# A change to a kernel

A Trainium2 kernel in raw Bass. Each change is traced through the code before it is run; then its result is given, and at the end why.

## The inputs

From the reference program:

~~~python
kernel_name = 'mk_flamingo_gated_d1_seqx_r4_e9f7d0'
~~~

The reference program's inputs, by name, type and shape:

~~~text
x: float32 [4, 512, 256]
ctx_1024: float32 [4, 512, 256]
mask_Bx1xSxS2_ik1: int32 [4, 1, 512, 512]
g_xattn: float32 [1]
g_ffn: float32 [1]
L0_xattn_adj: float32 [512, 512]
L0_xattn_Wq: float32 [256, 256]
L0_xattn_bq: float32 [256]
L0_xattn_Wk: float32 [256, 256]
L0_xattn_bk: float32 [256]
L0_xattn_Wv: float32 [256, 256]
L0_xattn_bv: float32 [256]
L0_xattn_Wo: float32 [256, 256]
L0_xattn_bo: float32 [256]
L0_ffn_gate_w: float32 [8, 256]
L0_ffn_w1: float32 [8, 256, 1024]
L0_ffn_b1: float32 [8, 1024]
L0_ffn_w2: float32 [8, 1024, 256]
L0_ffn_b2: float32 [8, 256]
~~~

## The kernel

This version passes the check below. Parts that the changes do not touch are left out, as marked.

~~~python
from contextlib import ExitStack
import concourse.bass as bass
from concourse import mybir
ALU = mybir.AluOpType
ACT = mybir.ActivationFunctionType
AX = mybir.AxisListType
F32 = mybir.dt.float32
BF16 = mybir.dt.bfloat16
I32 = mybir.dt.int32
ds = bass.ds
P = 128
EPS = 1e-5
SHUT = -1e30
BIG = 3e38
K_PARTS = (3, 3, 2)
PAIRS = sum(K_PARTS)
def build(nc, x, ctx_in, mask, g_xattn, g_ffn, adj, Wq, bq, Wk, bk, Wv, bv, Wo, bo,
          gate_w, w1, b1, w2, b2, out):
    B, S, E = x.shape
    X, _, DFF = w1.shape
    D = P // PAIRS
    H = E // D
    QT = S // P
    EC = E // P
    FC = DFF // P
    TOK = B * S
    NT = TOK // P
    SLOTS = NT + X - 1
    SLOTS_R = SLOTS + SLOTS % 2
    HG = 4
    NG = H // HG
    QH = 2
    GROUPS = QH * NG
    QPG = QT // QH
    TPG = QPG * HG
    TILES = GROUPS * TPG
    HALF = S // QH
    VW = 32
    assert (D, H, E, S) == (16, 16, 256, 512)
    NB = 6
    NS = 3
    NTB = 2
    LT = 4
    LE = 4
    LP = LE + 1
    LO = LP + QT
    LAG = LO + 1
    DVE_COPIES = (1, 4)
    def dve_copies(n):
        return n // 8 * len(DVE_COPIES) + sum(1 for i in range(n % 8) if i in DVE_COPIES)
    def act_copies(n):
        return n - dve_copies(n)
    def before(n, bufs):
        t = n % TILES
        if t >= bufs:
            return n - bufs
        if n < TILES:
            return None
        return n - t - 1 - (TILES - 1 - t) % bufs
    SETUP = 6
    NEXT = 8
    TAIL_A = [(13, "heads", 0), (14, "heads", 1), (17, "turn", 0), (18, "turn", 1), (21, "out", 0),
              (22, "out", 1), (30, "normed", 0), (31, "normed", 1), (35, "gate", (0, 1)), (41, "rank", 0)]
    USES = sorted([(10, "values", 0), (11, "values", 1)] + TAIL_A
# ... lines 65 to 69 left out
    LAST_USES = [u for u in USES if not u[1].startswith("next")]
    NEXT_USES = [(k, w, a) for k, w, a in USES if w.startswith("next")]
    ACT_AT, VE_AT, ACT_QK_AT, VE_QK_AT = 0, 1, 0, 2
    ROW_STEPS = {26: 0, 27: 1, 56: 2, 57: 3}
    SHIFT_STEP, EXP_STEP, PICK_STEP = 36, 35, 38
    STATS_STEP, NORM_STEP = 15, 20
    assert min(USES)[0] >= LAG and max(USES)[0] + 3 < LAG + TILES
    PER = len(USES)
    LAST_SHIFT = len(LAST_USES) - PER
    assert PER % 2 == 0 and len(NEXT_USES) == NEXT
    def at_step(uses, n):
        return [(i, w, a) for i, (k, w, a) in enumerate(uses) if k == n]
    def ready(b, i):
        return b * PER + (SETUP + NEXT + i + 1)
    def free(b, i):
        return b * (PER // 2) + (SETUP + NEXT + i) // 2
    with ExitStack() as st:
        def sb(name, shape, dt=F32):
            return st.enter_context(nc.sbuf_tensor(name, shape, dt))
        def sem(name):
            return st.enter_context(nc.semaphore(name))
# ... lines 91 to 113 left out
        mv = sb("mv", [P, QT, 2])
        rstd = sb("rstd", [P, QT])
        early = prob[:].rearrange("p n s -> p (n s)")
        zrow = early[0:1, 0:2 * E]
        gate_r = early[0:X, 2 * E:3 * E]
        rowsm = early[0:X * FC + 2 * EC, 3 * E:3 * E + P]
        colsm = sb("colsm", [P, X * FC + 4])
        gateT = sb("gateT", [P, EC, X])
        bvb = sb("bvb", [P, E])
# ... lines 123 to 125 left out
        logit = sb("logit", [P, QT, X])
        b1c = colsm[:, 0:X * FC]
        bqc = colsm[:, X * FC:X * FC + EC]
        bkc = colsm[:, X * FC + EC:X * FC + 2 * EC]
        rows = sb("rows", [P, 2, 2 * E])
# ... lines 131 to 135 left out
        hT = adjm[:].rearrange("p t s -> p (t s)").rearrange("p (u c t) -> p u c t", u=2, c=FC)
        xgT = xT[:].rearrange("p k (u t) -> p u k t", u=4)[:, 0:2]
# ... lines 138 to 142 left out
        rstd2 = sb("rstd2", [P, 2])
        ids = sb("ids", [P, B + 1, QT], I32)
        pair = sb("pair", [P, QT, 2], I32)
        posi = sb("posi", [P, QT], I32)
        empty = sb("empty", [P, TOK * X // P, 2], I32)
        slots = sb("slots", [P, SLOTS_R, 2], I32)
        eid = sb("eid", [P, SLOTS_R], I32)
        base_i = sb("base_i", [P, SLOTS_R], I32)
        gidx = sb("gidx", [P, 2], I32)
        sidx = sb("sidx", [P, 2], I32)
        ltri = sb("ltri", [P, P], BF16)
        ones = sb("ones", [P, P], BF16)
        onehot = sb("onehot", [P, QT, X], BF16)
# ... lines 156 to 161 left out
        dead = sb("dead", [P, B + 1])
        iot = sb("iot", [P, SLOTS_R], I32)
        key, place = (sb(n, [P, QT, X]) for n in ("key", "place"))
        mx, sm, em, km, wt, posf = (sb(n, [P, QT]) for n in ("mx", "sm", "em", "km", "wt", "posf"))
# ... lines 166 to 169 left out
        bank = [st.enter_context(nc.psum_tensor(f"bank{i}", [P, 512], F32)) for i in range(8)]
        sc_bank, tr_bank, pv_bank, sp_bank = bank[0:NS], bank[NS:NS + NTB], bank[5], bank[6:8]
        part_d = nc.dram_tensor("part_d", [2, 2, 3, D, H, S], BF16, kind="Internal").ap()
        rows_d = nc.dram_tensor("rows_d", [TOK + 1, 2 * E], F32, kind="Internal").ap()
        slot_d = nc.dram_tensor("slot_d", [X * TOK + P, 2], I32, kind="Internal").ap()
        x_v = x.rearrange("b (t p) e -> b p t e", p=P)
        c_v = ctx_in.rearrange("b (t p) e -> b p t e", p=P)
# ... lines 177 to 181 left out
        (s_wraw, s_small, s_bcast, s_x, s_ctx, s_mask, s_const, s_m, s_stat, s_mv, s_rstd,
         s_xn, s_p0, s_rest, s_p1, s_parts, s_stack, s_adjm, s_penal, s_v, s_score,
         s_xT, s_masked, s_exp, s_trans, s_cact, s_cdve, s_pv, s_osb, s_tg, s_vinit, s_first) = [
            sem(n) for n in (
                "wraw", "small", "bcast", "x", "ctx", "mask", "const", "m", "stat", "mv",
                "rstd", "xn", "p0", "rest", "p1", "parts", "stack", "adjm", "penal", "v",
                "score", "xT", "masked", "exp", "trans", "cact", "cdve", "pv", "osb", "tg", "vinit", "first")]
        s_waited = [sem("waited0"), sem("waited1")]
        s_partd, s_adj, t_x, t_out = ([sem(f"{n}{k}") for k in range(2)]
                                      for n in ("partd", "adj", "t_xres", "t_out"))
        r_fill, f_free = sem("r_fill"), sem("f_free")
        s_eps, t_eps, s_half = sem("eps"), sem("t_eps"), sem("half")
        s_md = [sem("md0"), sem("md1")]
        (t_rinv, t_attn, t_atT, t_x1, t_stat, t_mv, t_rstd, t_row, t_x2T, t_rowfree, r_dve, t_ones) = [
            sem("t_" + n) for n in (
                "rinv", "attn", "atT", "x1", "stat", "mv", "rstd", "row", "x2T", "rowfree", "r_dve", "ones")]
        (r_exp, r_sub, r_oh, r_pair, r_scat, r_free, r_ids, r_init, r_eid, r_w2,
         r_b2, r_mx, r_st, r_wt) = [sem("r_" + n) for n in (
             "exp", "sub", "oh", "pair", "scat", "free", "ids", "init", "eid",
             "w2", "b2", "mx", "st", "wt")]
        r_slots = [sem("r_slots0"), sem("r_slots1")]
        (f_xt, f_xgT, f_h, f_hT, f_y, f_tmp, f_out, f_gi, f_si) = [
            sem("f_" + n) for n in ("xt", "xgT", "h", "hT", "y", "tmp", "out", "gi", "si")]
        f_w1 = [sem("f_w1_0"), sem("f_w1_1")]
        f_row = [sem("f_row0"), sem("f_row1")]
        f_sc = [sem("f_sc0"), sem("f_sc1")]
        block = st.enter_context(nc.Block())
        def wait_apart(eng, s, value):
            eng.wait_ge(s, value)
            eng.sem_inc(s_waited[eng is nc.vector], 1)
        STACKED = 16 * 2 * len(K_PARTS)
        def tile_of(n):
            g, r = divmod(n % TILES, TPG)
            qh, hg = divmod(g, NG)
            q2, j = divmod(r, HG)
            return g, qh * QPG + q2, q2, hg * HG + j, j
        @block.sync
        def _(sp):
# ... lines 220 to 222 left out
            sp.dma_start(cin[:], c_v[0]).then_inc(s_ctx, 16)
            sp.dma_start(rowsm[0:X * FC, :], b1.rearrange("x (c p) -> (x c) p", p=P)).then_inc(s_small, 16)
            sp.dma_start(rowsm[X * FC:X * FC + EC, :], bq.rearrange("(c p) -> c p", p=P)).then_inc(s_small, 16)
            sp.dma_start(rowsm[X * FC + EC:X * FC + 2 * EC, :], bk.rearrange("(c p) -> c p", p=P)).then_inc(s_small, 16)
            sp.dma_start(gate_r, gate_w).then_inc(s_small, 16)
            sp.dma_start(maski[:], m_v[0]).then_inc(s_mask, 16)
            def load_adj(q0, q1):
                sp.dma_start(adjm[:, q0:q1], adj_v[:, q0:q1]).then_inc(s_adj[q0 > 0], 16)
# ... lines 231 to 236 left out
            def part_out(b, par, m, t):
                sp.wait_ge(s_parts, b * 4 + (2 * m + t + 1))
                for a in range(3):
                    sp.dma_start(part_d[par, t, a, :, m * (H // EC):(m + 1) * (H // EC)].rearrange(
                        "o d h s -> (o h) d s"), parts[:, t, m, a]).then_inc(s_partd[t], 16)
            def stack_in(par, t, h0, h1, done):
                at = 0
                for part, n in enumerate(K_PARTS):
                    if t == 0:
                        src = part_d[par, t, part, :, h0:h1].rearrange(
                            "o d h s -> o d (h s)").to_broadcast([n, D, (h1 - h0) * S])
                    else:
                        src = part_d[par, t, 0:n, :, h0:h1].rearrange("o a d h s -> (o a) d (h s)")
                    sp.dma_start(stack[D * at:D * (at + n), par, t, h0:h1].rearrange(
                        "p o h s -> p (o h s)"), src).then_inc(done, 16)
                    at += n
            def stack_parts(b, par):
                for m in range(EC):
                    for t in range(2):
                        part_out(b, par, m, t)
                for t in range(2):
                    sp.wait_ge(s_partd[t], b * 96 + 96)
                    stack_in(par, t, 0, H, s_stack)
            for m in range(EC):
                for t in range(2):
                    part_out(0, ds(0, 1), m, t)
                for t in range(2):
                    sp.wait_ge(s_partd[t], 48 * (m + 1))
                    stack_in(ds(0, 1), t, m * H // EC, (m + 1) * H // EC, (s_first, s_stack)[m])
            def load_xres(t, u):
                sp.dma_start(xres[:, u], xt_v[ds(t, 1)].rearrange("b p e -> p (b e)")).then_inc(t_x[u], 16)
            def tail_pair(b, t, k, nxt):
                for u in range(2):
                    sp.wait_ge(t_x1, b * 4 + k + u + 1)
                    if nxt is not None:
                        load_xres(nxt + u, u)
                for u in range(2):
                    sp.wait_ge(t_row, b * 4 + k + u + 1)
                    sp.dma_start(rows_d[ds((t + u) * P, P), :], rows[:, u]).then_inc(t_out[u], 16)
                for u in range(2):
                    sp.wait_ge(t_out[u], b * 32 + (8 * k + 16))
                    sp.wait_ge(t_x2T, b * 4 + k + u + 1)
                    sp.sem_inc(t_rowfree, 1)
            for u in range(2):
                load_xres(NT - 2 + u, u)
            with sp.Fori(0, B - 1) as b:
                sp.wait_ge(s_p0, b * 4 + 4)
                sp.dma_start(xin[:], x_v[ds(b + 1, 1)].rearrange("b p t e -> p (b t) e")).then_inc(s_x, 16)
                sp.dma_start(cin[:], c_v[ds(b + 1, 1)].rearrange("b p t e -> p (b t) e")).then_inc(s_ctx, 16)
                sp.wait_ge(s_adjm, b * QT + QT)
                sp.dma_start(maski[:], m_v[ds(b + 1, 1)].rearrange("b p t e -> p (b t) e")).then_inc(s_mask, 16)
                tail_pair(b, (b * QT + (NT - 2)) % NT, 0, b * QT)
                sp.wait_ge(s_masked, b * TILES + TILES // 2)
# ... lines 290 to 294 left out
            def load_w2(e):
                sp.dma_start(w2s[:, e], w2[e].rearrange("(c p) f -> p c f", p=P)).then_inc(r_w2, 16)
            last = B - 1
            tail_pair(last, last * QT - 2, 0, last * QT)
            sp.wait_ge(s_score, last * TILES)
            for e in range(X // 2):
                load_w2(e)
            tail_pair(last, last * QT, 2, last * QT + 2)
            sp.wait_ge(s_adjm, B * QT)
            sp.dma_start(b2b, b2.rearrange("(o x) e -> o (x e)", o=1).to_broadcast([P, X * E]).rearrange(
                "p (x e) -> p x e", x=X)).then_inc(r_b2, 16)
            sp.wait_ge(s_score, B * TILES)
            for e in range(X // 2, X):
                load_w2(e)
            tail_pair(B, NT - 2, 0, None)
            sp.wait_ge(r_eid, 1)
            def load_slots(s, u):
                at = sp.value_load(base_i[0:1, ds(s, 1)], min_val=0, max_val=X * TOK)
                sp.dma_start(slots[:, ds(s, 1), :].rearrange("p s a -> p (s a)"),
                             slot_d[ds(at, P), :]).then_inc(r_slots[u], 16)
            def load_w1(s, u):
                e = sp.value_load(eid[0:1, ds(s, 1)], min_val=0, max_val=X - 1)
                sp.dma_start(w1s[:, u], w1_v[ds(e, 1)].rearrange("x p k f -> p (x k) f")).then_inc(f_w1[u], 16)
            sp.wait_ge(r_free, B + 2)
            for u in range(2):
                load_slots(u, u)
            for u in range(2):
                load_w1(u, u)
            with sp.Fori(0, (SLOTS - 3) // 2) as i:
                for u in range(2):
                    sp.wait_ge(f_h, i * (2 * FC) + FC * (u + 1))
                    load_slots(i * 2 + (u + 2), u)
                    load_w1(i * 2 + (u + 2), u)
            sp.wait_ge(f_h, FC * (SLOTS - 2))
            load_slots(SLOTS - 1, 0)
            load_w1(SLOTS - 1, 0)
            for u in range(2):
                sp.wait_ge(f_sc[u], 16 * ((SLOTS + 1 - u) // 2))
        @block.gpsimd
        def _(po):
# ... lines 335 to 348 left out
            def numbers(dst, width, step, base):
                nonlocal n
                po.wait_ge(s_const, n)
                po.iota(iot[:, 0:width], pattern=[[step, width]], base=base,
                        channel_multiplier=0).then_inc(s_const, 1)
                po.wait_ge(s_const, n + 1)
                po.tensor_copy(dst, iot[:, 0:width]).then_inc(s_const, 1)
                n += 2
# ... lines 357 to 366 left out
            po.memset(logit[:], 0.0).then_inc(t_ones, 1)
            po.memset(empty[:, :, 0], TOK).then_inc(r_init, 1)
            po.memset(empty[:, :, 1], 0).then_inc(r_init, 1)
            po.memset(zrow, 0.0).then_inc(r_init, 1)
            po.wait_ge(r_init, 3)
            po.dma_start(slot_d[0:X * TOK].rearrange("(p s) a -> p s a", p=P), empty[:]).then_inc(r_fill, 16)
            po.dma_start(slot_d[X * TOK:], empty[:, 0]).then_inc(r_fill, 16)
            po.dma_start(rows_d[TOK:TOK + 1, :], zrow).then_inc(r_fill, 16)
            def masks(b, q0, q1):
                wait_apart(po, s_adj[q0 > 0], b * 16 + 16)
                for qt in range(q0, q1):
                    mf = maski[:, qt].bitcast(F32)
                    po.tensor_scalar(mf, maski[:, qt], 0.0, SHUT, ALU.is_equal, ALU.mult).then_inc(s_penal, 1)
                    po.wait_ge(s_penal, b * QT + qt + 1)
                    po.tensor_tensor(adjm[:, qt], mf, adjm[:, qt], ALU.add).then_inc(s_adjm, 1)
            def norm(b):
                wait_apart(po, s_mv, b * QT + QT)
                po.tensor_scalar(mv[:, :, 1], mv[:, :, 1], EPS, None, ALU.add).then_inc(s_eps, 1)
                po.wait_ge(s_eps, b + 1)
                po.tensor_tensor(rstd[:], mv[:, :, 1], minus_half[:], ALU.pow).then_inc(s_rstd, 1)
            def split(b, i, t, m, nxt):
                k = 2 * m + t + 1
                wait_apart(po, s_md[i % 2], free(b, i) + 1)
                po.tensor_copy(parts[:, t, m, 1], rest[:]).then_inc(s_p1, 1)
                po.wait_ge(s_p1, nxt * 4 + k)
                po.tensor_tensor(parts[:, t, m, 2], rest[:], parts[:, t, m, 1], ALU.subtract).then_inc(s_parts, 1)
            def splits(b, uses, nxt):
                for i, what, k in uses:
                    if what in ("next q", "next k"):
                        split(b, i, int(what == "next k"), k, nxt)
# ... lines 397 to 401 left out
            def tail_rstd(b, k):
                for u in range(2):
                    wait_apart(po, t_mv, b * 4 + k + u + 1)
                    po.tensor_scalar(mv2[:, u, 1:2], mv2[:, u, 1:2], EPS, None, ALU.add).then_inc(t_eps, 1)
                    po.wait_ge(t_eps, b * 4 + k + u + 1)
                    po.tensor_tensor(rstd2[:, u:u + 1], mv2[:, u, 1:2], minus_half[:, 0:1],
                                     ALU.pow).then_inc(t_rstd, 1)
            def to_slots(b):
                po.tensor_copy(pair[:, :, 0], ids[:, ds(b, 1), :].rearrange("p b t -> p (b t)")).then_inc(r_ids, 1)
                po.wait_ge(r_ids, b + 1)
                po.wait_ge(r_wt, b + 1)
                wait_apart(po, r_pair, b + 1)
                for t in range(QT):
                    po.indirect_dma_start(slot_d, bass.IndirectOffsetOnAxis(ap=posi[:, t:t + 1], axis=0),
                                          pair[:, t], None, bounds_check=X * TOK - 1,
                                          oob_is_err=False).then_inc(r_scat, 16)
                po.wait_ge(r_scat, b * (16 * QT) + 16 * QT)
                po.sem_inc(r_free, 1)
            po.wait_ge(r_fill, 48)
            with po.Fori(0, B - 1) as b:
                norm(b + 1)
                tail_rstd(b, 0)
# ... lines 424 to 431 left out
            tail_rstd(B - 1, 2)
            tail_rstd(B, 0)
            to_slots(B)
            def gather(s, i, u):
                po.wait_ge(r_slots[u], i * 16 + 16)
                po.tensor_copy(gidx[:, u:u + 1], slots[:, ds(s, 1), 0]).then_inc(f_gi, 1)
                wait_apart(po, f_gi, s + 1)
                po.indirect_dma_start(rows[:, u], None, rows_d,
                                      bass.IndirectOffsetOnAxis(ap=gidx[:, u:u + 1], axis=0)
                                      ).then_inc(f_row[u], 16)
            def scatter(s, u):
                po.tensor_copy(sidx[:, u:u + 1], slots[:, ds(s, 1), 0]).then_inc(f_si, 1)
                wait_apart(po, f_si, s + 1)
                po.indirect_dma_start(out_v, bass.IndirectOffsetOnAxis(ap=sidx[:, u:u + 1], axis=0),
                                      orow[:, u], None, bounds_check=TOK - 1,
                                      oob_is_err=False).then_inc(f_sc[u], 16)
            def scattered(i, u):
                po.wait_ge(f_sc[u], i * 16 + 16)
                po.sem_inc(f_free, 1)
            for u in range(2):
                gather(u, 0, u)
            with po.Fori(0, (SLOTS - 3) // 2) as i:
                for u in range(2):
                    po.wait_ge(f_out, i * 2 + u + 1)
                    gather(i * 2 + (u + 2), i + 1, u)
                    scatter(i * 2 + u, u)
                    scattered(i, u)
            for s in range(SLOTS - 3, SLOTS):
                po.wait_ge(f_out, s + 1)
                if s + 2 < SLOTS:
                    gather(s + 2, s // 2 + 1, s % 2)
                scatter(s, s % 2)
                scattered(s // 2, s % 2)
        @block.tensor
        def _(pe):
            def bank_free(b, i):
                k = SETUP + NEXT + i
                if not isinstance(b, int) or b > 0 or k >= 2:
                    pe.wait_ge(s_md[k % 2], free(b, i))
                return sp_bank[k % 2]
# ... lines 472 to 489 left out
            def turn_in(b, i, src, k):
                o = bank_free(b, i)
                for t in range(QT):
                    mm = pe.transpose(o[:, t * P:(t + 1) * P], src[:, t, k * P:(k + 1) * P], ident[:])
                mm.then_inc(s_m, 1)
            def project(b, i, w, src, m, k):
                o = bank_free(b, i) if k == 0 else sp_bank[i % 2]
                mm = pe.matmul(o[:], wT[:, w, k, m * P:(m + 1) * P], src[:, k],
                               start=k == 0, stop=k == EC - 1)
                if k == EC - 1:
                    mm.then_inc(s_m, 1)
# ... lines 501 to 517 left out
            def next_rest(b, i, what, k):
                if what == "next q":
                    project(b, i, 0, xT, k, 1)
                if what == "next k":
                    project(b, i, 1, cT, k, 1)
            def values(b, i, h):
                o = bank_free(b, i)
                for t in range(2):
                    for k in range(EC):
                        mm = pe.matmul(o[:, t * E:(t + 1) * E], cT[:, k, (2 * h + t) * P:(2 * h + t + 1) * P],
                                       wT[:, 2, k], start=k == 0, stop=k == EC - 1)
                mm.then_inc(s_m, 1)
            def tail_use(b, i, what, k):
                if what == "rank":
                    pe.wait_ge(r_oh, b + 1)
                    o = bank_free(b, i)
                    for t in range(QT):
                        pe.matmul(o[:, QT * X:(QT + 1) * X], ones[:], onehot[:, t], start=t == 0,
                                  stop=t == QT - 1)
                    pe.matmul(o[:, 0:QT * X], ltri[:], onehot[:].rearrange("p t x -> p (t x)"), start=True,
                              stop=False)
                    for t in range(QT - 1):
                        for t2 in range(t + 1, QT):
                            mm = pe.matmul(o[:, t2 * X:(t2 + 1) * X], ones[:], onehot[:, t], start=False,
                                           stop=t == QT - 2)
                    mm.then_inc(s_m, 1)
                    return
                if what == "gate":
                    pe.wait_ge(t_x2T, b * 4 + k[-1] + 1)
                    o = bank_free(b, i)
                    for j, kk in enumerate(k):
                        for c in range(EC):
                            mm = pe.matmul(o[:, j * X:(j + 1) * X], x2T[:, kk % 2, c], gateT[:, c],
                                           start=c == 0, stop=c == EC - 1)
                    mm.then_inc(s_m, 1)
                    return
                u = k % 2
                if what == "heads":
                    o = bank_free(b, i)
                    for a in range(NG):
                        mm = pe.transpose(o[:, a * P:(a + 1) * P], o_sb[:, a, int(k < 2), u * P:(u + 1) * P],
                                          ident[:])
                if what == "turn":
                    pe.wait_ge(t_attn, b * 4 + k + 1)
                    o = bank_free(b, i)
                    for c in range(EC):
                        mm = pe.transpose(o[:, c * P:(c + 1) * P], attn[:, u, c * P:(c + 1) * P], ident[:])
                if what == "out":
                    pe.wait_ge(t_atT, b * 4 + k + 1)
                    o = bank_free(b, i)
                    for c in range(EC):
                        mm = pe.matmul(o[:, 0:E], atT[:, u, c], wT[:, 3, c], start=c == 0, stop=c == EC - 1)
                if what == "normed":
                    pe.wait_ge(t_row, b * 4 + k + 1)
                    o = bank_free(b, i)
                    for c in range(EC):
                        mm = pe.transpose(o[:, c * P:(c + 1) * P], rows[:, u, E + c * P:E + (c + 1) * P],
                                          ident[:])
                mm.then_inc(s_m, 1)
            def scores(b, par, n):
                g, qt, q2, h, j = tile_of(n)
                m = n % TILES % NS
                if before(n, NS) is not None:
                    pe.wait_ge(s_masked, b * TILES + (before(n, NS) + 1))
                q = stack[:, par, 0, h, qt * P:(qt + 1) * P].rearrange("p o q -> p (o q)")
                k = stack[:, par, 1, h, :].rearrange("p o q -> p (o q)")
                pe.matmul(sc_bank[m][:], q, k, start=True, stop=True).then_inc(s_score, 1)
            def transposes(b, n):
                pe.wait_ge(s_exp, b * TILES + n + 1)
                if n >= NTB:
                    if (n - NTB) % 8 in DVE_COPIES:
                        pe.wait_ge(s_cdve, b * dve_copies(TILES) + dve_copies(n - NTB + 1))
                    else:
                        pe.wait_ge(s_cact, b * act_copies(TILES) + act_copies(n - NTB + 1))
                for c in range(QT):
                    mm = pe.transpose(tr_bank[n % NTB][:, c * P:(c + 1) * P], prob[:, n % TILES % NB, c * P:(c + 1) * P],
                                      ident[:])
                mm.then_inc(s_trans, 1)
            def weigh(b, g, c):
                if c == 0:
                    pe.wait_ge(s_cact, b * act_copies(TILES) + act_copies(TPG * (g + 1)))
                    pe.wait_ge(s_cdve, b * dve_copies(TILES) + dve_copies(TPG * (g + 1)))
                    pe.wait_ge(s_osb, b * GROUPS + (g + 2))
                hg = g % NG
                for j in range(HG):
                    mm = pe.matmul(pv_bank[32 * j:32 * j + 32, (g % 2) * HALF:(g % 2 + 1) * HALF],
                                   vals[:, c, hg * HG + j, :], pt[:, g % 2, c, j, :],
                                   start=c == 0, stop=c == QT - 1)
                if c == QT - 1:
                    mm.then_inc(s_pv, 1)
            def step(b, n, uses, last=False):
                if n < TILES or not last:
                    if n == 0:
# ... lines 611 to 642 left out
            for n in range(LAG, LO + TILES):
                step(B - 1, n, LAST_USES, True)
            pe.wait_ge(s_osb, B * GROUPS + 2)
            for i, (n, what, k) in enumerate(TAIL_A):
                tail_use(B, i + LAST_SHIFT, what, k)
            def expert(s, i, u):
                e = pe.value_load(eid[0:1, ds(s, 1)], min_val=0, max_val=X - 1)
                pe.wait_ge(f_row[u], i * 16 + 16)
                for k in range(EC):
                    mm = pe.transpose(bank[4 * u][:, k * P:(k + 1) * P], rows[:, u, E + k * P:E + (k + 1) * P],
                                      ident[:])
                mm.then_inc(f_xt, 1)
                pe.wait_ge(f_w1[u], i * 16 + 16)
                pe.wait_ge(f_xgT, s + 1)
                for c in range(FC):
                    o = bank[4 * u + 1 + c // 4][:, (c % 4) * P:(c % 4 + 1) * P]
                    for k in range(EC):
                        mm = pe.matmul(o, w1s[:, u, k, c * P:(c + 1) * P], xgT[:, u, k],
                                       start=k == 0, stop=k == EC - 1)
                    mm.then_inc(f_h, 1)
                for c in range(FC):
                    pe.wait_ge(f_hT, s * FC + c + 1)
                    mm = pe.matmul(bank[4 * u + 3][:, 0:E], hT[:, u, c],
                                   w2s[:, ds(e, 1), c, :].rearrange("p x e -> p (x e)"),
                                   start=c == 0, stop=c == FC - 1)
                mm.then_inc(f_y, 1)
            pe.wait_ge(r_eid, 1)
            pe.wait_ge(r_w2, 16 * X)
            with pe.Fori(0, SLOTS // 2) as i:
                for u in range(2):
                    expert(i * 2 + u, i, u)
            expert(SLOTS - 1, SLOTS // 2, 0)
        @block.scalar
        def _(act):
            for w in range(4):
# ... lines 678 to 680 left out
            act.wait_ge(s_m, 5)
            act.activation(colsm[:], sp_bank[0][:, 0:X * FC + 2 * EC], ACT.Copy).then_inc(s_tg, 1)
            act.wait_ge(s_tg, 1)
            act.activation(bqc, bqc, ACT.Copy, scale=float(D) ** -0.5).then_inc(s_md[0], 1)
# ... lines 685 to 702 left out
            def tail_use(b, i, what, k):
                if what not in ("turn", "normed"):
                    return
                act.wait_ge(s_m, ready(b, i))
                dst, done = (atT, t_atT) if what == "turn" else (x2T, t_x2T)
                act.activation(dst[:, k % 2], sp_bank[i % 2][:, 0:E].rearrange("p (k q) -> p k q", k=EC),
                               ACT.Copy).then_inc(done, 1)
                act.wait_ge(done, b * 4 + k + 1)
                act.sem_inc(s_md[i % 2], 1)
            def route_exp(b):
                act.wait_ge(r_sub, b + 1)
                act.activation(logit[:], logit[:], ACT.Exp).then_inc(r_exp, 1)
            def step(b, n, uses, last=False):
                c = n - LE
                if 0 <= c and (c < TILES or not last) and c % 8 not in DVE_COPIES:
# ... lines 718 to 748 left out
            for n in range(LAG, LO + TILES):
                step(B - 1, n, LAST_USES, True)
            for i, (n, what, k) in enumerate(TAIL_A):
                tail_use(B, i + LAST_SHIFT, what, k)
            route_exp(B)
            def expert(s, i, u):
                e = act.value_load(eid[0:1, ds(s, 1)], min_val=0, max_val=X - 1)
                act.wait_ge(f_xt, s + 1)
                act.activation(xgT[:, u], bank[4 * u][:, 0:E].rearrange("p (k q) -> p k q", k=EC),
                               ACT.Copy).then_inc(f_xgT, 1)
                for c in range(FC):
                    if c % 4 == 0:
                        act.wait_ge(f_h, s * FC + c + 4)
                    act.activation(hT[:, u, c], bank[4 * u + 1 + c // 4][:, (c % 4) * P:(c % 4 + 1) * P],
                                   ACT.Relu, bias=b1c[:, ds(e * FC + c, 1)]).then_inc(f_hT, 1)
            act.wait_ge(r_eid, 1)
            with act.Fori(0, SLOTS // 2) as i:
                for u in range(2):
                    expert(i * 2 + u, i, u)
            expert(SLOTS - 1, SLOTS // 2, 0)
        @block.vector
        def _(ve):
            def norm_stats(b):
                ve.wait_ge(s_x, b * 16 + 16)
                for t in range(QT):
                    ve.bn_stats(stats[:, t], xin[:, t]).then_inc(s_stat, 1)
                for t in range(QT):
                    wait_apart(ve, s_stat, b * QT + t + 1)
                    ve.bn_aggr(mv[:, t], stats[:, t]).then_inc(s_mv, 1)
            def norm(b):
                ve.wait_ge(s_rstd, b + 1)
                for t in range(QT):
                    ve.tensor_scalar(xin[:, t], xin[:, t], mv[:, t, 0:1], rstd[:, t:t + 1],
                                     ALU.subtract, ALU.mult).then_inc(s_xn, 1)
            def next_use(b, i, what, m, nxt):
                if what not in ("next q", "next k"):
                    return
                t = int(what == "next k")
                k = 2 * m + t + 1
                ve.wait_ge(s_p0, nxt * 4 + k)
                if not isinstance(nxt, int) or k > 1:
                    ve.wait_ge(s_parts, nxt * 4 + (k - 1))
                ve.scalar_tensor_tensor(out=rest[:], in0=sp_bank[i % 2][:], scalar=(bqc, bkc)[t][:, m:m + 1],
                                        in1=parts[:, t, m, 0], op0=ALU.add, op1=ALU.subtract
                                        ).then_inc(s_md[i % 2], 1)
            def values(b, i, h):
                ve.wait_ge(s_m, ready(b, i))
                for t in range(2):
                    ins = ve.tensor_tensor(vals[:, 2 * h + t, :, 0:D],
                                           sp_bank[i % 2][:, t * E:(t + 1) * E].rearrange("p (h d) -> p h d", d=D),
                                           bvb[:].rearrange("p (h d) -> p h d", d=D), ALU.add)
                    ins.then_inc((s_rest, s_v)[t], 1)
                ve.wait_ge(s_v, b * 2 + h + 1)
                ve.wait_ge(s_rest, b * 2 + h + 1)
                ve.sem_inc(s_md[i % 2], 1)
            def tail_use(b, i, what, k):
                o = sp_bank[i % 2]
                if what == "heads":
                    u = k % 2
                    o4 = o[:].rearrange("p (h w) -> p h w", w=VW)
                    ve.wait_ge(s_m, ready(b, i))
                    ve.reciprocal(rinv[:, u], o4[:, :, D]).then_inc(t_rinv, 1)
                    ve.wait_ge(t_rinv, b * 4 + k + 1)
                    ve.tensor_tensor(attn[:, u].rearrange("p (h d) -> p h d", d=D), o4[:, :, 0:D],
                                     rinv[:, u].rearrange("p (h o) -> p h o", o=1).to_broadcast([P, H, D]),
                                     ALU.mult).then_inc(t_attn, 1)
                    ve.wait_ge(t_attn, b * 4 + k + 1)
                    ve.sem_inc(s_md[i % 2], 1)
                if what == "out":
                    u = k % 2
                    r = rows[:, u]
                    ve.wait_ge(s_m, ready(b, i))
                    ve.wait_ge(t_x[u], b * 32 + (8 * (k - u) + 16))
                    ve.wait_ge(t_rowfree, b * 4 + k + 1)
                    ve.tensor_tensor(r[:, 0:E], o[:, 0:E], bob[:], ALU.add).then_inc(s_md[i % 2], 1)
                    ve.wait_ge(s_md[i % 2], free(b, i) + 1)
                    ve.scalar_tensor_tensor(out=r[:, 0:E], in0=r[:, 0:E], scalar=tg[:, 0:1], in1=xres[:, u],
                                            op0=ALU.mult, op1=ALU.add).then_inc(t_x1, 1)
                    ve.wait_ge(t_x1, b * 4 + k + 1)
                    ve.bn_stats(st2[:, u], r[:, 0:E]).then_inc(t_stat, 1)
                    wait_apart(ve, t_stat, b * 4 + k + 1)
                    ve.bn_aggr(mv2[:, u], st2[:, u]).then_inc(t_mv, 1)
                if what == "gate":
                    ve.wait_ge(s_m, ready(b, i))
                    t = (k[0] + 2) % 4
                    ve.tensor_copy(logit[:, t:t + len(k), :].rearrange("p t x -> p (t x)"),
                                   o[:, 0:len(k) * X]).then_inc(s_md[i % 2], 1)
                if what == "rank":
                    ve.wait_ge(s_m, ready(b, i))
                    place_tokens(b, i, o)
            def norm_row(b, k):
                u = k % 2
                r = rows[:, u]
                ve.wait_ge(t_rstd, b * 4 + k + 1)
                ve.tensor_scalar(r[:, E:2 * E], r[:, 0:E], mv2[:, u, 0:1], rstd2[:, u:u + 1],
                                 ALU.subtract, ALU.mult).then_inc(t_row, 1)
            def per_tile(ap):
                return ap.rearrange("p (t o) -> p t o", o=1).to_broadcast([P, QT, X])
            def per_expert(ap):
                return ap.rearrange("p (o x) -> p o x", o=1).to_broadcast([P, QT, X])
            ROUTE_LINKS = 9
            class Links:
                k = 0
            def link(ins, b):
                Links.k += 1
                ins.then_inc(r_dve, 1)
                ve.wait_ge(r_dve, b * ROUTE_LINKS + Links.k)
            def route_shift(b, i):
                ve.wait_ge(s_md[i % 2], free(b, i) + 1)
                Links.k = 0
                link(ve.tensor_reduce(mx[:], logit[:], AX.X, ALU.max), b)
                ve.tensor_tensor(logit[:], logit[:], per_tile(mx[:]), ALU.subtract).then_inc(r_sub, 1)
            def route_pick(b):
# ... lines 862 to 871 left out
                link(ve.tensor_tensor(wt[:], wt[:], em[:], ALU.mult), b)
                ve.tensor_scalar(pair[:].bitcast(F32)[:, :, 1], wt[:], tg[:, 1:2], None, ALU.mult).then_inc(r_wt, 1)
            def place_tokens(b, i, o):
                ve.tensor_tensor(place[:], o[:, 0:QT * X].rearrange("p (t x) -> p t x", x=X),
                                 per_expert(region[:]), ALU.add).then_inc(r_mx, 1)
                ve.wait_ge(r_mx, b + 1)
                ve.tensor_tensor(region[:], region[:], o[:, QT * X:(QT + 1) * X], ALU.add).then_inc(s_md[i % 2], 1)
                ve.tensor_tensor(place[:], place[:], onehot[:], ALU.mult).then_inc(r_st, 1)
                ve.wait_ge(r_st, b + 1)
                link(ve.tensor_reduce(posf[:], place[:], AX.X, ALU.add), b)
                assert Links.k == ROUTE_LINKS
                ve.tensor_scalar(posi[:], posf[:], dead[:, ds(b, 1)], None, ALU.add).then_inc(r_pair, 1)
            gate_i = next(i for i, (n, w, k) in enumerate(USES) if w == "gate")
            last_gate_i = next(i for i, (n, w, k) in enumerate(LAST_USES) if w == "gate")
            def step(b, n, uses, last=False):
                c = n - LE
                if 0 <= c and (c < TILES or not last) and c % 8 in DVE_COPIES:
# ... lines 889 to 942 left out
            ve.wait_ge(s_vinit, 2)
            ve.wait_ge(s_const, 19)
            ve.wait_ge(t_ones, 2)
            ve.wait_ge(r_fill, 48)
            ve.sem_inc(t_rowfree, 2)
            ve.sem_inc(r_free, 1)
            ve.sem_inc(s_osb, 2)
            for n in range(LAG):
                step(0, n, USES)
# ... lines 952 to 954 left out
            for n in range(LAG, LO + TILES + 1):
                step(B - 1, n, LAST_USES, True)
            for i, (n, what, k) in enumerate(TAIL_A):
                if what == "normed":
# ... lines 959 to 964 left out
            def then(ins):
                nonlocal done
                done += 1
                ins.then_inc(r_dve, 1)
                ve.wait_ge(r_dve, done)
# ... lines 970 to 985 left out
            then(ve.tensor_reduce(ef[:], cmp_s[:], AX.X, ALU.add))
            then(ve.tensor_scalar(eid[:], ef[:], float(X - 1), None, ALU.min))
            then(ve.tensor_tensor(cmp_s[:], cmp_s[:],
                                  span[:].rearrange("p (o x) -> p o x", o=1).to_broadcast([P, SLOTS_R, X]), ALU.mult))
            then(ve.tensor_reduce(bf[:], cmp_s[:], AX.X, ALU.add))
            then(ve.scalar_tensor_tensor(out=bf[:], in0=slotn[:], scalar=float(P), in1=bf[:], op0=ALU.mult,
                                         op1=ALU.add))
            ve.tensor_scalar(base_i[:], bf[:], float(X * TOK), None, ALU.min).then_inc(r_eid, 1)
            def expert(s, i, u):
                e = ve.value_load(eid[0:1, ds(s, 1)], min_val=0, max_val=X - 1)
                ve.wait_ge(f_y, s + 1)
                ve.wait_ge(r_slots[u], i * 16 + 16)
                ve.tensor_tensor(ytmp[:, u], bank[4 * u + 3][:, 0:E],
                                 b2b[:, ds(e, 1), :].rearrange("p x e -> p (x e)"), ALU.add).then_inc(f_tmp, 1)
                ve.wait_ge(f_tmp, s + 1)
                ve.wait_ge(f_free, s + 1)
                ve.scalar_tensor_tensor(out=orow[:, u], in0=ytmp[:, u],
                                        scalar=slots[:].bitcast(F32)[:, ds(s, 1), 1], in1=rows[:, u, 0:E],
                                        op0=ALU.mult, op1=ALU.add).then_inc(f_out, 1)
            ve.sem_inc(f_free, 2)
            ve.wait_ge(r_eid, 1)
            ve.wait_ge(r_b2, 16)
            with ve.Fori(0, SLOTS // 2) as i:
                for u in range(2):
                    expert(i * 2 + u, i, u)
            expert(SLOTS - 1, SLOTS // 2, 0)
_INS = ["x", "ctx_1024", "mask_Bx1xSxS2_ik1", "g_xattn", "g_ffn", "L0_xattn_adj", "L0_xattn_Wq",
        "L0_xattn_bq", "L0_xattn_Wk", "L0_xattn_bk", "L0_xattn_Wv", "L0_xattn_bv", "L0_xattn_Wo",
        "L0_xattn_bo", "L0_ffn_gate_w", "L0_ffn_w1", "L0_ffn_b1", "L0_ffn_w2", "L0_ffn_b2"]
def kernel(**inputs):
# ... lines 1016 to 1020 left out
    for name in _INS:
        a = np.ascontiguousarray(inputs[name])
        arrays[f"in_{name}"] = a
        args.append(nc.dram_tensor(f"in_{name}", a.shape, mybir.dt.from_np(a.dtype), kind="ExternalInput").ap())
    shape = inputs["x"].shape
    out = nc.dram_tensor("out_y", shape, F32, kind="ExternalOutput").ap()
# ... lines 1027 to 1030 left out
~~~

## The check

Each version is built for the chip and then run in the instruction-level simulator with its race detector on. The run must end, and the outputs must be finite and agree with the reference within bounds. A version can fail by a data race, a semaphore race, a deadlock, NaN or inf, wrong values, a read of memory that it has not written, or a refusal by the build. The simulator fills memory that was never written with NaN and refuses most reads of bytes that still belong to an earlier tile.

## Change 1, to the kernel above

~~~diff
--- before.py
+++ after.py
@@ -114,7 +114,7 @@
         mv = sb("mv", [P, QT, 2])
         rstd = sb("rstd", [P, QT])
         early = prob[:].rearrange("p n s -> p (n s)")
-        zrow = early[0:1, 0:2 * E]
+        zrow = early[0:1, 0:E]
         gate_r = early[0:X, 2 * E:3 * E]
         rowsm = early[0:X * FC + 2 * EC, 3 * E:3 * E + P]
         colsm = sb("colsm", [P, X * FC + 4])
@@ -149,6 +149,7 @@
         eid = sb("eid", [P, SLOTS_R], I32)
         base_i = sb("base_i", [P, SLOTS_R], I32)
         gidx = sb("gidx", [P, 2], I32)
+        xidx = sb("xidx", [P, 2], I32)
         sidx = sb("sidx", [P, 2], I32)
         ltri = sb("ltri", [P, P], BF16)
         ones = sb("ones", [P, P], BF16)
@@ -170,7 +171,8 @@
         bank = [st.enter_context(nc.psum_tensor(f"bank{i}", [P, 512], F32)) for i in range(8)]
         sc_bank, tr_bank, pv_bank, sp_bank = bank[0:NS], bank[NS:NS + NTB], bank[5], bank[6:8]
         part_d = nc.dram_tensor("part_d", [2, 2, 3, D, H, S], BF16, kind="Internal").ap()
-        rows_d = nc.dram_tensor("rows_d", [TOK + 1, 2 * E], F32, kind="Internal").ap()
+        x1_d = nc.dram_tensor("x1_d", [TOK + 1, E], F32, kind="Internal").ap()
+        xn_d = nc.dram_tensor("xn_d", [TOK + 1, E], F32, kind="Internal").ap()
         slot_d = nc.dram_tensor("slot_d", [X * TOK + P, 2], I32, kind="Internal").ap()
         x_v = x.rearrange("b (t p) e -> b p t e", p=P)
         c_v = ctx_in.rearrange("b (t p) e -> b p t e", p=P)
@@ -200,10 +202,11 @@
              "exp", "sub", "oh", "pair", "scat", "free", "ids", "init", "eid",
              "w2", "b2", "mx", "st", "wt")]
         r_slots = [sem("r_slots0"), sem("r_slots1")]
-        (f_xt, f_xgT, f_h, f_hT, f_y, f_tmp, f_out, f_gi, f_si) = [
-            sem("f_" + n) for n in ("xt", "xgT", "h", "hT", "y", "tmp", "out", "gi", "si")]
+        (f_xt, f_xgT, f_h, f_hT, f_y, f_tmp, f_out, f_gi, f_xi, f_si) = [
+            sem("f_" + n) for n in ("xt", "xgT", "h", "hT", "y", "tmp", "out", "gi", "xi", "si")]
         f_w1 = [sem("f_w1_0"), sem("f_w1_1")]
         f_row = [sem("f_row0"), sem("f_row1")]
+        f_x1 = [sem("f_x1_0"), sem("f_x1_1")]
         f_sc = [sem("f_sc0"), sem("f_sc1")]
         block = st.enter_context(nc.Block())
         def wait_apart(eng, s, value):
@@ -272,9 +275,10 @@
                         load_xres(nxt + u, u)
                 for u in range(2):
                     sp.wait_ge(t_row, b * 4 + k + u + 1)
-                    sp.dma_start(rows_d[ds((t + u) * P, P), :], rows[:, u]).then_inc(t_out[u], 16)
+                    sp.dma_start(x1_d[ds((t + u) * P, P), :], rows[:, u, 0:E]).then_inc(t_out[u], 16)
+                    sp.dma_start(xn_d[ds((t + u) * P, P), :], rows[:, u, E:2 * E]).then_inc(t_out[u], 16)
                 for u in range(2):
-                    sp.wait_ge(t_out[u], b * 32 + (8 * k + 16))
+                    sp.wait_ge(t_out[u], b * 64 + (16 * k + 32))
                     sp.wait_ge(t_x2T, b * 4 + k + u + 1)
                     sp.sem_inc(t_rowfree, 1)
             for u in range(2):
@@ -315,18 +319,19 @@
             def load_w1(s, u):
                 e = sp.value_load(eid[0:1, ds(s, 1)], min_val=0, max_val=X - 1)
                 sp.dma_start(w1s[:, u], w1_v[ds(e, 1)].rearrange("x p k f -> p (x k) f")).then_inc(f_w1[u], 16)
+            load_w1(0, 0)
             sp.wait_ge(r_free, B + 2)
             for u in range(2):
                 load_slots(u, u)
-            for u in range(2):
-                load_w1(u, u)
+            load_w1(1, 1)
             with sp.Fori(0, (SLOTS - 3) // 2) as i:
                 for u in range(2):
+                    sp.wait_ge(f_xt, i * 2 + u + 1)
+                    load_slots(i * 2 + (u + 2), u)
                     sp.wait_ge(f_h, i * (2 * FC) + FC * (u + 1))
-                    load_slots(i * 2 + (u + 2), u)
                     load_w1(i * 2 + (u + 2), u)
+            load_slots(SLOTS - 1, 0)
             sp.wait_ge(f_h, FC * (SLOTS - 2))
-            load_slots(SLOTS - 1, 0)
             load_w1(SLOTS - 1, 0)
             for u in range(2):
                 sp.wait_ge(f_sc[u], 16 * ((SLOTS + 1 - u) // 2))
@@ -371,7 +376,8 @@
             po.wait_ge(r_init, 3)
             po.dma_start(slot_d[0:X * TOK].rearrange("(p s) a -> p s a", p=P), empty[:]).then_inc(r_fill, 16)
             po.dma_start(slot_d[X * TOK:], empty[:, 0]).then_inc(r_fill, 16)
-            po.dma_start(rows_d[TOK:TOK + 1, :], zrow).then_inc(r_fill, 16)
+            for d in (x1_d, xn_d):
+                po.dma_start(d[TOK:TOK + 1, :], zrow).then_inc(r_fill, 16)
             def masks(b, q0, q1):
                 wait_apart(po, s_adj[q0 > 0], b * 16 + 16)
                 for qt in range(q0, q1):
@@ -417,7 +423,7 @@
                                           oob_is_err=False).then_inc(r_scat, 16)
                 po.wait_ge(r_scat, b * (16 * QT) + 16 * QT)
                 po.sem_inc(r_free, 1)
-            po.wait_ge(r_fill, 48)
+            po.wait_ge(r_fill, 64)
             with po.Fori(0, B - 1) as b:
                 norm(b + 1)
                 tail_rstd(b, 0)
@@ -432,13 +438,19 @@
             tail_rstd(B - 1, 2)
             tail_rstd(B, 0)
             to_slots(B)
-            def gather(s, i, u):
-                po.wait_ge(r_slots[u], i * 16 + 16)
+            def gather_normed(s, i, u):
+                wait_apart(po, r_slots[u], i * 16 + 16)
                 po.tensor_copy(gidx[:, u:u + 1], slots[:, ds(s, 1), 0]).then_inc(f_gi, 1)
                 wait_apart(po, f_gi, s + 1)
-                po.indirect_dma_start(rows[:, u], None, rows_d,
+                po.indirect_dma_start(rows[:, u, E:2 * E], None, xn_d,
                                       bass.IndirectOffsetOnAxis(ap=gidx[:, u:u + 1], axis=0)
                                       ).then_inc(f_row[u], 16)
+            def gather_x(s, i, u):
+                po.tensor_copy(xidx[:, u:u + 1], slots[:, ds(s, 1), 0]).then_inc(f_xi, 1)
+                wait_apart(po, f_xi, s + 1)
+                po.indirect_dma_start(rows[:, u, 0:E], None, x1_d,
+                                      bass.IndirectOffsetOnAxis(ap=xidx[:, u:u + 1], axis=0)
+                                      ).then_inc(f_x1[u], 16)
             def scatter(s, u):
                 po.tensor_copy(sidx[:, u:u + 1], slots[:, ds(s, 1), 0]).then_inc(f_si, 1)
                 wait_apart(po, f_si, s + 1)
@@ -449,17 +461,24 @@
                 po.wait_ge(f_sc[u], i * 16 + 16)
                 po.sem_inc(f_free, 1)
             for u in range(2):
-                gather(u, 0, u)
+                gather_normed(u, 0, u)
+            for u in range(2):
+                gather_x(u, 0, u)
             with po.Fori(0, (SLOTS - 3) // 2) as i:
                 for u in range(2):
-                    po.wait_ge(f_out, i * 2 + u + 1)
-                    gather(i * 2 + (u + 2), i + 1, u)
+                    wait_apart(po, f_xt, i * 2 + u + 1)
+                    gather_normed(i * 2 + (u + 2), i + 1, u)
+                    wait_apart(po, f_out, i * 2 + u + 1)
+                    gather_x(i * 2 + (u + 2), i + 1, u)
                     scatter(i * 2 + u, u)
                     scattered(i, u)
             for s in range(SLOTS - 3, SLOTS):
+                if s + 2 < SLOTS:
+                    po.wait_ge(f_xt, s + 1)
+                    gather_normed(s + 2, s // 2 + 1, s % 2)
                 po.wait_ge(f_out, s + 1)
                 if s + 2 < SLOTS:
-                    gather(s + 2, s // 2 + 1, s % 2)
+                    gather_x(s + 2, s // 2 + 1, s % 2)
                 scatter(s, s % 2)
                 scattered(s // 2, s % 2)
         @block.tensor
@@ -645,13 +664,14 @@
             pe.wait_ge(s_osb, B * GROUPS + 2)
             for i, (n, what, k) in enumerate(TAIL_A):
                 tail_use(B, i + LAST_SHIFT, what, k)
-            def expert(s, i, u):
-                e = pe.value_load(eid[0:1, ds(s, 1)], min_val=0, max_val=X - 1)
+            def turn_rows(i, u):
                 pe.wait_ge(f_row[u], i * 16 + 16)
                 for k in range(EC):
                     mm = pe.transpose(bank[4 * u][:, k * P:(k + 1) * P], rows[:, u, E + k * P:E + (k + 1) * P],
                                       ident[:])
                 mm.then_inc(f_xt, 1)
+            def expert(s, i, u, last=False):
+                e = pe.value_load(eid[0:1, ds(s, 1)], min_val=0, max_val=X - 1)
                 pe.wait_ge(f_w1[u], i * 16 + 16)
                 pe.wait_ge(f_xgT, s + 1)
                 for c in range(FC):
@@ -660,6 +680,8 @@
                         mm = pe.matmul(o, w1s[:, u, k, c * P:(c + 1) * P], xgT[:, u, k],
                                        start=k == 0, stop=k == EC - 1)
                     mm.then_inc(f_h, 1)
+                if not last:
+                    turn_rows(i + u, 1 - u)
                 for c in range(FC):
                     pe.wait_ge(f_hT, s * FC + c + 1)
                     mm = pe.matmul(bank[4 * u + 3][:, 0:E], hT[:, u, c],
@@ -668,10 +690,11 @@
                 mm.then_inc(f_y, 1)
             pe.wait_ge(r_eid, 1)
             pe.wait_ge(r_w2, 16 * X)
+            turn_rows(0, 0)
             with pe.Fori(0, SLOTS // 2) as i:
                 for u in range(2):
                     expert(i * 2 + u, i, u)
-            expert(SLOTS - 1, SLOTS // 2, 0)
+            expert(SLOTS - 1, SLOTS // 2, 0, True)
         @block.scalar
         def _(act):
             for w in range(4):
@@ -751,21 +774,25 @@
             for i, (n, what, k) in enumerate(TAIL_A):
                 tail_use(B, i + LAST_SHIFT, what, k)
             route_exp(B)
-            def expert(s, i, u):
-                e = act.value_load(eid[0:1, ds(s, 1)], min_val=0, max_val=X - 1)
+            def turned_rows(s, u):
                 act.wait_ge(f_xt, s + 1)
                 act.activation(xgT[:, u], bank[4 * u][:, 0:E].rearrange("p (k q) -> p k q", k=EC),
                                ACT.Copy).then_inc(f_xgT, 1)
+            def expert(s, i, u, last=False):
+                e = act.value_load(eid[0:1, ds(s, 1)], min_val=0, max_val=X - 1)
                 for c in range(FC):
                     if c % 4 == 0:
                         act.wait_ge(f_h, s * FC + c + 4)
                     act.activation(hT[:, u, c], bank[4 * u + 1 + c // 4][:, (c % 4) * P:(c % 4 + 1) * P],
                                    ACT.Relu, bias=b1c[:, ds(e * FC + c, 1)]).then_inc(f_hT, 1)
+                if not last:
+                    turned_rows(s + 1, 1 - u)
             act.wait_ge(r_eid, 1)
+            turned_rows(0, 0)
             with act.Fori(0, SLOTS // 2) as i:
                 for u in range(2):
                     expert(i * 2 + u, i, u)
-            expert(SLOTS - 1, SLOTS // 2, 0)
+            expert(SLOTS - 1, SLOTS // 2, 0, True)
         @block.vector
         def _(ve):
             def norm_stats(b):
@@ -943,7 +970,7 @@
             ve.wait_ge(s_vinit, 2)
             ve.wait_ge(s_const, 19)
             ve.wait_ge(t_ones, 2)
-            ve.wait_ge(r_fill, 48)
+            ve.wait_ge(r_fill, 64)
             ve.sem_inc(t_rowfree, 2)
             ve.sem_inc(r_free, 1)
             ve.sem_inc(s_osb, 2)
@@ -994,7 +1021,7 @@
             def expert(s, i, u):
                 e = ve.value_load(eid[0:1, ds(s, 1)], min_val=0, max_val=X - 1)
                 ve.wait_ge(f_y, s + 1)
-                ve.wait_ge(r_slots[u], i * 16 + 16)
+                ve.wait_ge(f_x1[u], i * 16 + 16)
                 ve.tensor_tensor(ytmp[:, u], bank[4 * u + 3][:, 0:E],
                                  b2b[:, ds(e, 1), :].rearrange("p x e -> p (x e)"), ALU.add).then_inc(f_tmp, 1)
                 ve.wait_ge(f_tmp, s + 1)
~~~

### Trace

1. The hunks, in order.
- `zrow` shrinks to E columns of `prob`'s storage.
- New `xidx` tile, [P, 2] I32.
- `rows_d` splits into `x1_d` and `xn_d`, each [TOK+1, E].
- New semaphores `f_xi` and `f_x1[0..1]`.
- `tail_pair` issues two stores per row half, with `t_out` thresholds doubled.
- sync: `load_w1(0, 0)` moves before the `r_free` wait, `load_slots` in the loop moves behind `f_xt`, and the last `load_slots` moves above the last `f_h` wait.
- gpsimd: the fill becomes four DMAs (`r_fill` 64), and `gather` splits into `gather_normed` and `gather_x`.
- tensor: `turn_rows(s+1)` moves between the first and second products of s.
- scalar: `turned_rows(s+1)` moves to the end of expert s.
- vector: `r_fill` becomes 64, and the wait on `r_slots[u]` becomes `f_x1[u]`.

2. Fill. The DMAs are two into `slot_d` and one each into `x1_d` and `xn_d`, so 4*16 = 64. Both printed waits say 64. `zrow` is [1, E], matching each destination row, and `r_init` 3 covers its memset. Closed for the printed lines.

3. `t_out`. Each `tail_pair` adds 32 to `t_out[u]`. For k=0 the wait is 64b+32, and for k=2 it is 64b+64. The final `tail_pair(B, ..., 0, None)` waits 64B+32. Both stores share one semaphore, but only their full sum is awaited before `t_rowfree`. Sources `rows[:, u, 0:E]` and `rows[:, u, E:2*E]` together match the old row. Correct.

4. Early `load_w1(0, 0)`. It follows `wait_ge(r_eid, 1)`, so `eid` is written. That vector increment follows the final rank product and thus the tensor engine's earlier work, and the scalar exp was awaited by the routing. Any storage declaration of `w1s` is left out. No printed line shows a conflict.

5. Row halves. `gather_normed(s+2)` writes `rows[:, u, E:2*E]` after `f_xt >= s+1`, so the transposes of s have read it. `gather_x(s+2)` writes the other half after `f_out >= s+1`. Is `gidx` still in use? Gather s raised `f_row`, the transposes waited for it, and `f_xt` came after, so it is free. `xidx` is free through `f_x1` and then `f_out`. Vector's read of `slots` column s now rests on `f_x1[u]`, whose gather follows gpsimd's `r_slots` wait. That chain holds.

6. `turn_rows(i + u, 1 - u)`. For s=0 it is `turn_rows(0, 1)`, waiting 16 on `f_row[1]`. For s=1 it is `turn_rows(1, 0)`, waiting 32 on `f_row[0]`. For s=SLOTS-2 it gives index SLOTS//2, parity 0. The counts fit. It writes `bank[4*(1-u)]`, whose previous content scalar copied before the `f_xgT >= s+1` just awaited. `xgT[:, 1-u]` is rewritten after `f_xt >= s+2`, which tensor issues after the matmuls of s-1. The Trainium skill's TensorE page says MATMULs start and complete in program order, so both are ordered.

7. Is `bank[4*u+3]` free for the second product of s? Vector reads it for s-2. Formerly `gather(s)` waited for `f_out >= s-1`. Now `gather_normed(s)` precedes that wait. In a middle trip, `turn_rows(s+1)` stands before the second product. Its `f_row` comes from `gather_normed(s+1)`, which gpsimd issues after `f_out >= s-1`. That closes middle trips.

8. Last expert, s=SLOTS-1: `last=True` skips `turn_rows`. Its other waits are `f_w1[0]`, `f_xgT` and `f_hT`. Sync loads its weights on `f_h` alone, and scalar waits on `f_xt` and `f_h`. In the gpsimd tail loop, `gather_normed(SLOTS-1)` comes before `f_out >= SLOTS-2`, after only `f_out >= SLOTS-3`. Nothing therefore orders the write of bank 3 behind vector's read for SLOTS-3. This is an unordered PSUM pair, although normal pacing keeps the two far apart.

9. `r_slots`. In the loop, `load_slots(s+2, u)` waits `f_xt >= s+1`. That implies `f_row` of s, `gather_normed(s)` and its wait on `r_slots[u]`. So the previous threshold has been consumed before the same semaphore is raised again. For i=0, u=0: `f_xt >= 1`, hence `r_slots[0] >= 16` was passed before `load_slots(2, 0)`.

10. Is the same true of the trailing `load_slots(SLOTS-1, 0)`? Take SLOTS=11 as a sample odd count. The loop has 4 trips. The last trip does:
- `f_xt >= 7`, `load_slots(8, 0)`, `f_h >= 7*FC`, `load_w1(8, 0)`;
- `f_xt >= 8`, `load_slots(9, 1)`, `f_h >= 8*FC`, `load_w1(9, 1)`.

Then `load_slots(10, 0)` is issued with no further wait. The general rule would need `f_xt >= 9`. The old code stood behind `f_h >= 9*FC`, which implied rows 8 were gathered.

11. Does `f_h >= 8*FC` imply it indirectly? That count ends with expert 7's first product. `turn_rows` for rows 8 follows it in program order, so it is not implied. `f_xt >= 8` covers rows 0..7, whose last gather is `gather_normed(7)`. `gather_normed(8)` is later on gpsimd. No completion wait on `load_slots(8, 0)` stands before `load_slots(10, 0)` on sync.

12. Consequence: both DMAs may be in flight on `r_slots[0]`. Before slot 8 its value is 64, and gpsimd waits for 80 in `gather_normed(8, 4, 0)`. Increments from slot 10's DMA can help reach 80 while part of slot 8's column is missing. The DMA page of the Trainium skill warns of two in-flight DMAs sharing one semaphore, whose early engine completions can fill the count. The same sync queue does not cure this.

13. Other semaphores. `f_row[u]` is raised again only after `f_xt`, and `f_x1[u]` only after `f_out`. `f_w1[u]` is raised again only after the `f_h` of its previous user. `f_gi` and `f_xi` rise once per slot in order. No cycle appears: `turn_rows(s+1)` needs `f_out` through s-2, and vector obtains that from completed second products.

14. Two faults stand. The shared `r_slots[0]` count is reached first, around slot SLOTS-3's gather. The bank 3 pair comes only at the final expert. Both are missing orderings at the loop's end rather than certain collisions in time. The expected first report is the semaphore race, with the PSUM race as the alternative.

Verdict before the run: it fails with a semaphore race (chance of passing: 7 in 100).

### Result

The version failed with a semaphore race.

~~~text
SemaphoreRace: SP (I-581) increments semaphore 175:r_slots0 from 176 to 192 and is not ordered after Pool (I-922)'s wait for it >= 176, which can be met by SP (I-498) (incremented it to 176) and also by this update: on hardware the wait may pass after either.
~~~

## Trying a fix

Steps 10 to 12 found it. With SLOTS = 23, `load_slots(20, 0)` raises `r_slots0` to 176 and the trailing `load_slots(22, 0)` raises it to 192, unordered against Pool's wait for 176. It needs `f_xt >= SLOTS - 2`; step 8's bank pair needs its own wait.

~~~diff
--- before.py
+++ after.py
@@ -331,4 +331,5 @@
                     sp.wait_ge(f_h, i * (2 * FC) + FC * (u + 1))
                     load_w1(i * 2 + (u + 2), u)
+            sp.wait_ge(f_xt, SLOTS - 2)
             load_slots(SLOTS - 1, 0)
             sp.wait_ge(f_h, FC * (SLOTS - 2))
@@ -683,4 +684,6 @@
                 if not last:
                     turn_rows(i + u, 1 - u)
+                else:
+                    pe.wait_ge(f_out, s - 1)
                 for c in range(FC):
                     pe.wait_ge(f_hT, s * FC + c + 1)
~~~

`f_xt >= 21` follows `f_row` of slot 20 and so Pool's wait for 176. In the last expert, `f_out >= 21` follows vector's read of bank 3 for slot 20. Neither wait needs anything issued behind it: expert 19 turns rows 20, and vector's expert 20 needs only earlier scatters, so a deadlock is unlikely. The remaining risk is storage that `w1s` likely shares through a left-out line, or a pair near the end that the first report hid. Chance of passing: 88 in 100.

The patched version passed the check.

The passing run bears out both waits together; neither was tested alone, and the patched version was not run on a chip. It cures the fault and keeps the last slot load ahead of `f_h` 21·FC. It gives up some overlap: product 22 awaits slot 20's output, though `f_tmp` would cover the bank read. "It needs `f_xt >= SLOTS - 2`" is too strict: a sync wait for `r_slots0` at 176 before the last slot load would also order the increment, after the ones that Pool's wait counts. "needs only earlier scatters" is false: vector's expert 20 also awaits `f_y` 21 and `gather_x(20)` through `f_x1[0]`.

## Why change 1 failed

The deciding rule comes from the Trainium skill's DMA page: with two DMAs in flight on one semaphore, early engine completions can fill the count. A chip could then gather with unlanded indices. That needs slot 20's load to be still unfinished after more expert work, which is unlikely and not run. Before the change, `sp.wait_ge(f_h, FC * (SLOTS - 2))` stood ahead of the last slot load and implied that slot 20 was gathered.

The trace in hindsight. The verdict was right. Steps 10 to 12 decided it. Their sample SLOTS = 11 gives 4 trips; with the real 23 the same formulas give 10.

Step 1 is wrong that `tail_pair` issues two stores per row half: it issues one store for each half, two for each `rows[:, u]`. Step 4 leaned on the unprinted storage of `w1s`, and "normal pacing" in step 8 was a guess.

Step 8's second fault, slot 22's product into `bank[3]` against vector's read for slot 20, was not reported in any run. The code shows no ordering there: the tail gathers slot 22 before `f_out` 21. In the first kernel that gather stood behind `f_out` 21. The patched version orders the pair with `pe.wait_ge(f_out, s - 1)` in the last expert.

To carry over. When a peeled last load is moved above a wait, check that the waits still before it imply either that the consumer has passed its previous wait on the same semaphore or that the increments which that wait counts have all arrived; the loop body's own guard does not cover the extra trip.
